# A change to a kernel

A Trainium2 kernel in Tile for eight cores. Each change is traced through the code before it is run; then its result is given, and at the end why.

## The inputs

From the reference program:

~~~python
kernel_name = 'mk_decoder_postln_d1_seqx_r8_076132'
~~~

The reference program's inputs, by name, type and shape, before any split over the cores:

~~~text
x: bfloat16 [16, 56, 256]
ctx_2048: bfloat16 [16, 1500, 256]
L0_attn_w_qkv: bfloat16 [768, 256]
L0_attn_w_out: bfloat16 [256, 256]
L0_attn_w_c1: bfloat16 [64, 256]
L0_attn_w_c2: bfloat16 [1, 64]
L0_xattn_wq: bfloat16 [256, 256]
L0_xattn_bq: bfloat16 [256]
L0_xattn_wkv: bfloat16 [512, 256]
L0_xattn_bkv: bfloat16 [512]
L0_xattn_wp: bfloat16 [256, 256]
L0_xattn_bp: bfloat16 [256]
L0_ffn_gate_w: bfloat16 [256, 8]
L0_ffn_gate_b: bfloat16 [8]
L0_ffn_w1: bfloat16 [8, 256, 1024]
L0_ffn_b1: bfloat16 [8, 1024]
L0_ffn_w2: bfloat16 [8, 1024, 256]
L0_ffn_b2: bfloat16 [8, 256]
~~~

## The kernel

This version passes the check below. Parts that the changes do not touch are left out, as marked.

~~~python
import ml_dtypes
import numpy as np
from concourse import mybir
from concourse.kernels.custom_comms.mesh import tile_mesh_allgather_device
F32 = mybir.dt.float32
BF = mybir.dt.bfloat16
I32 = mybir.dt.int32
I8 = mybir.dt.int8
ALU = mybir.AluOpType
AF = mybir.ActivationFunctionType
AX = mybir.AxisListType
ET = mybir.EngineType
S, D, H, DH = 56, 256, 16, 16
M, MP = 1500, 1504
MT = 12
E, F = 8, 1024
NEG = -1e30
CORES = ("core_a", "core_b", "hbm")
def input_shard_spec():
    return {"x": (CORES, None, None), "ctx_2048": (CORES, None, None)}
def _tables():
    inv_freq = (1.0 / np.float32(10000.0) ** (np.arange(0, DH, 2, dtype=np.float32) / np.float32(DH))).astype(np.float32)
    fr = np.outer(np.arange(S, dtype=np.float32), inv_freq).astype(np.float32)
    emb = np.concatenate([fr, fr], axis=-1)
    cos, sin = np.cos(emb), np.sin(emb)
    sgn = np.where(np.arange(DH) % 2 == 0, -1.0, 1.0).astype(np.float32)
    cosT = np.tile(cos.T, (8, 1))
    sinT = np.tile((sin * sgn[None, :]).T, (8, 1))
    p = np.arange(128)
    hmask = (p[:, None] // DH == np.arange(8)[None, :]).astype(np.float32) * (DH ** -0.5)
    kb = np.zeros((128, 2), np.float32)
# ... lines 32 to 38 stand in the diff
    maskA = np.where(q[None, :] > (p % S)[:, None], NEG, 0.0)
    b = np.concatenate([np.eye(128), maskT, maskA], axis=1).astype(ml_dtypes.bfloat16)
    return f, b
def kernel(tc, ins, outs):
    nc = tc.nc
    out = outs[0]
    x, ctx = ins["x"], ins["ctx_2048"]
    V, A, G, P, SY = nc.vector, nc.scalar, nc.gpsimd, nc.tensor, nc.sync
    with (
        tc.sbuf_pool(name="c", bufs=1) as c,
        tc.sbuf_pool(name="w2", bufs=2) as wk,
        tc.psum_pool(name="psm", bufs=2) as psm,
        tc.psum_pool(name="pso", bufs=1) as pso,
    ):
        scp = {}
        def sc_tile():
            return scp["p"].tile([128, 2, 512], F32, name="sc")
        def hp_tile():
            return scp["p"].tile([128, 8, S], F32, name="hp")[:]
        cache = {}
        def T(shape, dt, name):
            if name not in cache:
                cache[name] = c.tile(shape, dt, name=name)
            return cache[name]
        def bc(ap, axis, shape):
            return ap.unsqueeze(axis).to_broadcast(shape)
        def rows(b):
            return slice(64 * b, 64 * b + S)
        ones = T([128, 128], BF, "ones")
        V.memset(ones[:], 1.0)
        wz = T([128, 512], BF, "wz")
        V.memset(wz[:], 0.0)
# ... lines 71 to 77 stand in the diff
        cT = [T([128, 2, MP], BF, f"cT{b}") for b in range(2)]
        cflat = ctx[:, :, :].rearrange("b m d -> (b m) d")
        xn = T([112, 256], BF, "xn")
        SY.dma_start(out=xn[:], in_=x[:, :, :].rearrange("b s d -> (b s) d"))
        SY.dma_start_transpose(wqkvT[:], ins["L0_attn_w_qkv"][:, :])
        A.dma_start(out=bt[:], in_=nc.inline_tensor(btab, name="btab")[:])
        A.dma_start(out=ft[:], in_=nc.inline_tensor(ftab, name="ftab")[:])
        SY.dma_start_transpose(wkvT[:], ins["L0_xattn_wkv"][:, :])
        SY.dma_start_transpose(cT[0][:], cflat[0:MP, :])
        SY.dma_start_transpose(woT[:], ins["L0_attn_w_out"][:, :])
# ... lines 88 to 101 stand in the diff
        G.dma_start(out=brow[0:1, 0:256], in_=ins["L0_xattn_bq"][:].unsqueeze(0))
        G.dma_start(out=wpn[:], in_=ins["L0_xattn_wp"][:, :].rearrange("(t p) d -> p t d", p=128))
        G.dma_start(out=brow[0:1, 768:1024], in_=ins["L0_xattn_bp"][:].unsqueeze(0))
        G.dma_start(out=brow[0:1, 1024:1032], in_=ins["L0_ffn_gate_b"][:].unsqueeze(0))
        G.dma_start(out=b1r[0:64, :], in_=ins["L0_ffn_b1"][:, :].rearrange("e (t p) -> (e t) p", p=128))
        G.dma_start(out=gw[:], in_=ins["L0_ffn_gate_w"][:, :].rearrange("(k p) e -> p k e", p=128))
        G.dma_start(out=b2t[0:8, :], in_=ins["L0_ffn_b2"][:, :])
        w1 = [T([128, 2, F], BF, f"w1_{e}") for e in range(E)]
        w2 = [T([128, 8, D], BF, f"w2_{e}") for e in range(E)]
        for e in range(E):
            SY.dma_start(out=w1[e][:], in_=ins["L0_ffn_w1"][e, :, :].rearrange("(k p) f -> p k f", p=128))
        for e in range(E):
            SY.dma_start(out=w2[e][:], in_=ins["L0_ffn_w2"][e, :, :].rearrange("(t p) d -> p t d", p=128))
        mhalf = T([128, 1], F32, "mhalf")
        V.memset(mhalf[:], -0.5)
        Pt = [T([128, 8, 2, 64], BF, f"Pt{i}") for i in range(3)]
        for t in Pt:
            V.memset(t[:, :, :, S:64], 1.0)
        vs = T([128, 8, 33], BF, "vs")
        V.memset(vs[:, :, 32:33], 1.0)
        vc = [T([128, MT, 8, 33], BF, f"vc{b}") for b in range(2)]
        for b in range(2):
            V.memset(vc[b][:, :, :, 32:33], 1.0)
        res = T([128, 256], BF, "res")
        V.memset(res[:], 0.0)
        rcs = T([128, 4, 8, 1], F32, "rcs")
        oTc = T([128, 2, 2, 64], BF, "oTc")
        x2T = [T([128, 2, 2, 64], BF, f"x2T{i}") for i in range(2)]
        ysT = T([128, E, 2, 2, 64], BF, "ysT")
        cbT = T([128, 128], BF, "cbT")
        for t in (oTc, *x2T, cbT, ysT):
            G.memset(t[:], 0.0)
        def qsteps(src, t, dst, iv, sc):
            V.tensor_scalar(out=t, in0=src, scalar1=iv, scalar2=127.0, op0=ALU.mult, op1=ALU.min)
            V.tensor_scalar(out=dst, in0=t, scalar1=-127.0, scalar2=sc, op0=ALU.max, op1=ALU.mult)
        def qscale(am, sc, iv):
            V.tensor_scalar(out=sc, in0=am, scalar1=1.0 / 127.0, scalar2=1e-8, op0=ALU.mult, op1=ALU.max)
            V.reciprocal(out=iv, in_=sc)
        def qdq_w(src, nm):
            g = 2
            am, sc, iv = T([128, g], F32, nm + "am"), T([128, g], F32, nm + "sc"), T([128, g], F32, nm + "iv")
            t, dq = T([128, g, 256], I8, nm + "qt"), T([128, g, 256], BF, nm + "dq")
            V.tensor_reduce(out=am[:], in_=src[:], axis=AX.X, op=ALU.max, apply_absolute_value=True)
# ... lines 145 to 156 stand in the diff
            V.bn_stats(out=st[rw], in_=r)
            V.bn_aggr(out=mv[rw], in_=st[rw])
            V.tensor_scalar(out=rs[rw], in0=mv[rw, 1:2], scalar1=1e-5, scalar2=None, op0=ALU.add)
            G.tensor_tensor(out=rs[rw], in0=rs[rw], in1=mhalf[rw], op=ALU.pow)
            for d in o if isinstance(o, tuple) else (o,):
                V.tensor_scalar(out=d, in0=r, scalar1=mv[rw, 0:1], scalar2=rs[rw, 0:1], op0=ALU.subtract, op1=ALU.mult)
        def pv_norm(po, dst, i):
            V.reciprocal(out=rcs[:, i], in_=po[:, :, 32:33])
            for h in range(2):
                r = slice(64 * h, 64 * h + 64)
                V.tensor_tensor(out=dst[r], in0=po[r, :, 16 * h : 16 * h + 16], in1=rcs[r, i].to_broadcast([64, 8, 16]), op=ALU.mult)
        n112 = 2 * S
        def neg_max_diag(mx, nm):
            parts = []
            cur = T([128, 8], F32, nm + "cur")
            V.tensor_scalar(out=cur[0:n112], in0=mx, scalar1=-1.0, scalar2=None, op0=ALU.mult)
            for i in range(2):
                hi = T([128, 8], BF, f"{nm}hi{i}")
                V.tensor_copy(out=hi[0:n112], in_=cur[0:n112])
                if i == 0:
                    V.tensor_tensor(out=cur[0:n112], in0=cur[0:n112], in1=hi[0:n112], op=ALU.subtract)
                dm = T([128, 8, n112], BF, f"{nm}dm{i}")
                V.tensor_tensor(out=dm[0:n112], in0=bc(ident[0:n112, 0:n112], 1, [n112, 8, n112]), in1=bc(hi[0:n112], 2, [n112, 8, n112]), op=ALU.mult)
                parts.append(dm)
            return parts
        def add_shift(dst, parts, h, n, start):
# ... lines 183 to 303 stand in the diff
                for t in (t0, t0 + 1):
                    n = min(128, MP - t * 128)
                    for k in range(2):
                        P.matmul(ps[0:n, t - t0, :], lhsT=cT[b][:, k, t * 128 : t * 128 + n], rhs=wkvT[:, k, 256:512], start=k == 0, stop=k == 1)
                for t in (t0, t0 + 1):
                    n = min(128, MP - t * 128)
                    dst = vc[b][0:n, t, :, 0:32].rearrange("k p (h d) -> k h p d", h=2)
                    src = ps[0:n, t - t0, :].rearrange("k (h p d) -> k h p d", h=2, p=8)
                    if b == 0:
                        A.copy(out=dst, in_=src)
                    else:
                        V.tensor_tensor(out=dst, in0=src, in1=bvb[0:n, :].rearrange("k (h p d) -> k h p d", h=2, p=8), op=ALU.add)
        def shift_parts(b):
            mx3 = T([128, 8, 3], F32, "mx3")
            c0 = 0 if b == 0 else MP - M
            for h in range(2):
                for j in range(4):
                    for ci in range(3):
                        sa = psm.tile([128, 512], F32, name="mm")
                        P.matmul(sa[0:n112, 0:500], lhsT=pair(qc[b][h], j), rhs=kT[b][:, h, c0 + 500 * ci : c0 + 500 * ci + 500], start=True, stop=True)
                        V.tensor_reduce(out=mx3[0:n112, 4 * h + j, ci : ci + 1], in_=sa[0:n112, 0:500], axis=AX.X, op=ALU.max)
            mx = T([128, 8], F32, "mxc")
            V.tensor_reduce(out=mx[0:n112], in_=mx3[0:n112], axis=AX.X, op=ALU.max)
            return neg_max_diag(mx[0:n112], "gs")
        def scores(b, t, parts=None):
            n = min(128, MP - t * 128)
            ps = sc_tile()
            for h in range(2):
                if parts:
                    add_shift(ps[0:n, h, 0:448], parts, h, n, True)
                P.matmul(ps[0:n, h, 0:448], lhsT=kT[b][:, h, t * 128 : t * 128 + n], rhs=qc[b][h][:].rearrange("p h q -> p (h q)"), start=not parts, stop=True, skip_group_check=True)
            return ps
        def exps(b, t, ps):
            n = min(128, MP - t * 128)
            edge = t == (0 if b else MT - 1)
            kw = dict(bias=kbias[0:n, b : b + 1]) if edge else {}
            A.activation(out=Pt[(MT * b + t) % 3][0:n, :, :, 0:S].rearrange("k p h q -> k h p q"), in_=ps[0:n, :, 0:448].rearrange("k h (p q) -> k h p q", q=S), func=AF.Exp, **kw)
        def pv(b, t, po):
            n = min(128, MP - t * 128)
            pt = Pt[(MT * b + t) % 3]
            for p in range(8):
                P.matmul(po[:, p, :], lhsT=pt[0:n, p].rearrange("k h q -> k (h q)"), rhs=vc[b][0:n, t, p], start=t == 0 and p == 0, stop=t == MT - 1, skip_group_check=True)
        def po_tile():
            return pso.tile([128, 8, 33], F32, name="po")
        def chain0(b, po):
            ocb = T([128, 8, 16], F32, f"oc{b}")
            pv_norm(po, ocb, 2 + b)
            oc = ocb[:].rearrange("q p d -> q (p d)")
            if b == 0:
                V.tensor_tensor(out=oc, in0=oc, in1=bvo[:], op=ALU.add)
            am, sc, iv = T([128, 1], F32, f"oam{b}"), T([128, 1], F32, f"osc{b}"), T([128, 1], F32, f"oiv{b}")
            V.tensor_reduce(out=am[:], in_=oc, axis=AX.X, op=ALU.max, apply_absolute_value=True)
            sw = pso.tile([128, 2], F32, name="ch")
            P.matmul(sw[:, 0:1], lhsT=swap, rhs=am[:], start=True, stop=True)
            V.tensor_tensor(out=am[:], in0=am[:], in1=sw[:, 0:1], op=ALU.max)
            qscale(am[:], sc[:], iv[:])
            oq, oi = T([128, 128], BF, f"oq{b}"), T([128, 128], I8, f"oi{b}")
            qsteps(oc, oi[:], oq[:], iv[:], sc[:])
        def chain1(b):
            tp = pso.tile([128, 128], BF, name="ch")
            P.transpose(tp[:], T([128, 128], BF, f"oq{b}")[:], ident)
            V.tensor_copy(out=oTc[:, :, b, :], in_=tp[:].rearrange("p (h q) -> p h q", h=2))
        def chain2(b):
            pr = pso.tile([128, 256], F32, name="ch")
# ... lines 368 to 374 stand in the diff
            V.tensor_tensor(out=xh[1][:], in0=x2[:], in1=xh[0][:], op=ALU.subtract)
        def chain3(b, i):
            tp = pso.tile([128, 2, 128], BF, name="ch")
# ... lines 378 to 385 stand in the diff
            for i in range(4):
                P.matmul(gp[:], lhsT=tok(x2T[i // 2], i % 2), rhs=gw[:, i % 2, :], start=False, stop=i == 3)
            lg, mx, g = T([128, 8], F32, f"lg{b}"), T([128, 8], F32, f"mx{b}"), T([128, 3], F32, f"gt{b}")
            V.tensor_copy(out=lg[:], in_=gp[:])
            V.max(out=mx[:], in_=lg[:])
            V.tensor_tensor(out=g[:, 0:1], in0=mx[:, 0:1], in1=mx[:, 1:2], op=ALU.subtract)
        def gating1(b):
            lg, mx, g = T([128, 8], F32, f"lg{b}"), T([128, 8], F32, f"mx{b}"), T([128, 3], F32, f"gt{b}")
            A.activation(out=g[:, 1:2], in_=g[:, 0:1], func=AF.Tanh, scale=0.5)
            c0, c1, cbb = T([128, 8], F32, f"c0{b}"), T([128, 8], F32, f"c1{b}"), T([128, 8], BF, f"cbb{b}")
            V.tensor_scalar(out=g[:, 2:3], in0=g[:, 1:2], scalar1=-0.5, scalar2=0.5, op0=ALU.mult, op1=ALU.add)
            V.tensor_scalar(out=c0[:], in0=lg[:], scalar1=mx[:, 0:1], scalar2=g[:, 1:2], op0=ALU.is_ge, op1=ALU.mult)
            V.tensor_scalar(out=c1[:], in0=lg[:], scalar1=mx[:, 1:2], scalar2=g[:, 2:3], op0=ALU.is_ge, op1=ALU.mult)
            V.tensor_tensor(out=cbb[:], in0=c0[:], in1=c1[:], op=ALU.add)
        def gating2(b, cp):
            cbb = T([128, 8], BF, f"cbb{b}")
            for e in range(E):
                P.matmul(cp[:, e, :], lhsT=cbb[:, e : e + 1].to_broadcast([128, 128]), rhs=ident[:, rows(b)], start=True, stop=True)
            cB = T([128, 8, S], F32, f"cB{b}")
            A.copy(out=cB[:].rearrange("p e q -> p (e q)"), in_=cp.rearrange("p e q -> p (e q)"))
        def ffn_w1(b, e, hp, pe_bias=False):
            if pe_bias:
                P.matmul(hp, lhsT=b1r[:], rhs=bc(ident[:, 8 * e : 8 * e + 8], 2, [128, 8, S]), start=True, stop=False, skip_group_check=True)
            for f in range(8):
                for k in range(2):
                    P.matmul(hp[:, f, :], lhsT=w1[e][:, k, f * 128 : (f + 1) * 128], rhs=x2T[0][:, k, b, 0:S], start=k == 0 and not pe_bias, stop=k == 1, skip_group_check=True)
            return hp
        def ffn_bias(e, hp):
            ha = T([128, 8, S], F32, f"ha{e % 4}")
            V.tensor_tensor(out=ha[:], in0=hp, in1=bc(b1T[:, 8 * e : 8 * e + 8], 2, [128, 8, S]), op=ALU.add)
            return ha[:]
        def ffn_act(b, e, ha):
            A.activation(out=T([128, 8, S], BF, f"hs{b}{e}")[:], in_=ha, func=AF.Gelu_apprx_tanh)
        GROUPS = ((0, 4), (4, 7), (7, 8))
        def ffn_w2(b, e, yp):
            hs = T([128, 8, S], BF, f"hs{b}{e}")
            i = e - [g0 for g0, g1 in GROUPS if g0 <= e < g1][0]
            for k in range(2):
                for f in range(8):
                    P.matmul(yp[:, i, k, :], lhsT=w2[e][:, f, k * 128 : (k + 1) * 128], rhs=hs[:, f, :], start=f == 0, stop=f == 7)
        def y_tile():
            return psm.tile([128, 4, 2, S], F32, name="mm")
        def ffn_scale(b, g, yp):
            e0, e1 = GROUPS[g]
            cB = T([128, 8, S], F32, f"cB{b}")
            for k in range(2):
                V.tensor_tensor(out=ysT[:, e0:e1, k, b, 0:S], in0=yp[:, 0 : e1 - e0, k, :], in1=cB[:, e0:e1, :], op=ALU.mult)
        def ffn_acc0(b, fp):
            tp = pso.tile([8, 128], BF, name="ch")
            P.transpose(tp[:], T([128, 8], BF, f"cbb{b}")[:], ident)
            V.tensor_copy(out=cbT[0:8, :], in_=tp[:])
            for i in range(2):
                for k in range(2):
                    P.matmul(fp[:, k * 128 : (k + 1) * 128], lhsT=tok(x2T[i], k), rhs=ident, start=i == 0 and k == 0, stop=False, skip_group_check=True)
            P.matmul(fp[:], lhsT=cbT[:], rhs=b2t[:], start=False, stop=False, skip_group_check=True)
        def ffn_acc(b, g, fp):
            e0, e1 = GROUPS[g]
            for e in range(e0, e1):
                for k in range(2):
                    P.matmul(fp[:, k * 128 : (k + 1) * 128], lhsT=tok(ysT[:, e], k), rhs=ident, start=False, stop=e == E - 1, skip_group_check=True)
        def ffn_end(b, fp):
            layernorm(fp[rows(b), :], res[rows(b)], f"l3{b}", rows(b))
        psc = tc.psum_pool(name="psc", bufs=2)
        scp["p"] = psc.__enter__()
# ... lines 450 to 487 stand in the diff
            steps[20].append(lambda: chain3(0, 0))
            steps[21].append(lambda: chain3(0, 1))
            steps[22].append(lambda: gating0(0))
            pos, pss = {}, {}
            for i in range(2):
                pss[i] = scores(0, i)
            for i in range(24):
                b, t = divmod(i, MT)
                exps(b, t, pss[i])
                if i + 2 < 24:
                    pss[i + 2] = scores(*divmod(i + 2, MT))
                if t == 0:
                    pos[b] = po_tile()
                pv(b, t, pos[b])
                for f in steps[i]:
                    f()
            psc.__exit__(None, None, None)
            psh = tc.psum_pool(name="psh", bufs=4)
            scp["p"] = psh.__enter__()
            def w2s(b, e):
                g = [i for i, (e0, e1) in enumerate(GROUPS) if e0 <= e < e1][0]
                if e == GROUPS[g][0]:
                    ys[b, g] = y_tile()
                ffn_w2(b, e, ys[b, g])
                if e == GROUPS[g][1] - 1 and b:
                    ffn_scale(b, g, ys[b, g])
            ys = {}
# ... lines 515 to 555 left out
            fp = pso.tile([128, 256], F32, name="po")
            ffn_acc0(0, fp)
            ffn_acc(0, 0, fp)
            w2s(0, 7)
            ffn_scale(0, 2, ys[0, 2])
            w2s(1, 0)
            ffn_acc(0, 1, fp)
            ffn_acc(0, 2, fp)
            ffn_end(0, fp)
            for e in range(1, 4):
                w2s(1, e)
            fp = hp_tile().rearrange("p f q -> p (f q)")[:, 0:256]
            ffn_acc0(1, fp)
            for e in range(4, 7):
                w2s(1, e)
            ffn_acc(1, 0, fp)
            w2s(1, 7)
            ffn_acc(1, 1, fp)
            ffn_acc(1, 2, fp)
            ffn_end(1, fp)
        ok, okn = T([128, 32], F32, "ok"), T([128, 1], F32, "okn")
        rc = rcs[:].rearrange("p i j o -> p (i j o)")
        onef = T([128, 1], F32, "onef")
        V.memset(onef[:], 1.0)
        V.tensor_scalar(out=ok[:], in0=rc, scalar1=1e-30, scalar2=None, op0=ALU.is_gt)
        V.scalar_tensor_tensor(out=ok[:], in0=rc, scalar=1e20, in1=ok[:], op0=ALU.is_lt, op1=ALU.mult, accum_out=okn[:])
        cnt = pso.tile([1, 1], F32, name="ch")
        P.matmul(cnt[:], lhsT=okn[:], rhs=onef[:], start=True, stop=True)
        flag = T([1, 1], I32, "flag")
        V.tensor_copy(out=flag[:], in_=cnt[:])
# ... lines 586 to 592 stand in the diff
                for t in range(MT):
                    exps(b, t, scores(b, t, parts))
                    pv(b, t, po)
                chain0(b, po)
                chain1(b)
                chain2(b)
                chain3(b, 0)
                chain3(b, 1)
                gating0(b)
                gating1(b)
                gating2(b, y_tile()[:].rearrange("p a k q -> p (a k) q"))
                for e in range(E):
                    ffn_act(b, e, ffn_w1(b, e, y_tile()[:].rearrange("p a k q -> p (a k) q"), True))
                fp = pso.tile([128, 256], F32, name="po")
                ffn_acc0(b, fp)
                for g, (e0, e1) in enumerate(GROUPS):
                    yp = y_tile()
                    for e in range(e0, e1):
                        ffn_w2(b, e, yp)
                    ffn_scale(b, g, yp)
                    ffn_acc(b, g, fp)
                ffn_end(b, fp)
        every = T([128, 8, 256], BF, "every")
        tile_mesh_allgather_device(tc, every[:], res[:], "R p f -> S p R f", replica_groups=[list(range(8))])
        for b in range(2):
            (SY, A)[b].dma_start(out=out[:, :, :].rearrange("(r b) s d -> b s r d", b=2)[b], in_=every[rows(b), :, :])
~~~

## The check

Each version is built for the chip and then run in the instruction-level simulator with its race detector on. The run must end, and the outputs must be finite and agree with the reference within bounds. A version can fail by a data race, a semaphore race, a deadlock, NaN or inf, wrong values, a read of memory that it has not written, or a refusal by the build. The simulator fills memory that was never written with NaN and refuses most reads of bytes that still belong to an earlier tile. Tile gives a tile its slot at its first write; tiles of one tag take their slots in the order in which the code first writes them, while other ready work may be reordered; a deadlock over slots is found when the kernel is built.

## Change 1, to the kernel above

~~~diff
--- before.py
+++ after.py
@@ -32,7 +32,7 @@
     kb[92:96, 0] = NEG
     kb[0:4, 1] = NEG
     swap = (p[:, None] == (p[None, :] + 64) % 128).astype(np.float32)
-    f = np.concatenate([cosT, sinT, hmask, kb, swap, np.eye(128)], axis=1).astype(np.float32)
+    f = np.concatenate([cosT, sinT, hmask, kb, swap], axis=1).astype(np.float32)
     k = p % 64
     q = np.arange(S)
     maskT = np.where((k[:, None] > q[None, :]) | (k[:, None] >= S), NEG, 0.0)
@@ -71,7 +71,7 @@
         ftab, btab = _tables()
         ft = T([128, ftab.shape[1]], F32, "ft")
         bt = T([128, btab.shape[1]], BF, "bt")
-        xT = T([128, 2, 112], BF, "xT")
+        xT = T([128, 2, 2, 64], BF, "xT")
         wqkvT = T([128, 2, 768], BF, "wqkvT")
         wkvT = T([128, 2, 512], BF, "wkvT")
         woT = T([128, 2, 256], BF, "woT")
@@ -88,14 +88,14 @@
         SY.dma_start_transpose(cT[1][:], cflat[2 * M - MP : 2 * M, :])
         ident, maskT, maskA = bt[:, 0:128], bt[:, 128:184], bt[:, 184:240]
         cosT, sinT = ft[:, 0:56], ft[:, 56:112]
-        hmask, kbias, swap, identf = ft[:, 112:120], ft[:, 120:122], ft[:, 122:250], ft[:, 250:378]
+        hmask, kbias, swap = ft[:, 112:120], ft[:, 120:122], ft[:, 122:250]
         brow = T([128, 1032], BF, "brow")
         wqn = T([128, 2, 256], BF, "wqn")
         wpn = T([128, 2, 256], BF, "wpn")
         b1r = T([128, 128], BF, "b1r")
         gw = T([128, 2, 8], BF, "gw")
         b2t = T([128, 256], BF, "b2t")
-        for t in (brow, b1r, b2t):
+        for t in (xT, brow, b1r, b2t):
             V.memset(t[:], 0.0)
         G.dma_start(out=wqn[:], in_=ins["L0_xattn_wq"][:, :].rearrange("(t p) d -> p t d", p=128))
         G.dma_start(out=brow[0:1, 256:768], in_=ins["L0_xattn_bkv"][:].unsqueeze(0))
@@ -145,12 +145,14 @@
             qscale(am[:], sc[:], iv[:])
             for i in range(g):
                 qsteps(src[:, i], t[:, i], dq[:, i], iv[:, i : i + 1], sc[:, i : i + 1])
+        def qdq_w_T(nm, copy):
+            dq = T([128, 2, 256], BF, nm + "dq")
             tp = psm.tile([128, 2, 256], BF, name="mm")
             for k in range(2):
-                for i in range(g):
+                for i in range(2):
                     P.transpose(tp[:, k, i * 128 : (i + 1) * 128], dq[:, i, k * 128 : (k + 1) * 128], ident)
             wT = T([128, 2, 256], BF, nm + "T")
-            A.copy(out=wT[:], in_=tp[:])
+            copy(out=wT[:], in_=tp[:])
             return wT
         def layernorm(r, o, nm, rw):
             st, mv, rs = T([128, 6], F32, nm + "st"), T([128, 2], F32, nm + "mv"), T([128, 1], F32, nm + "rs")
@@ -183,121 +185,132 @@
             for i, dm in enumerate(parts):
                 P.matmul(dst, lhsT=ones[0:n112, 0:n], rhs=dm[0:n112, 4 * h : 4 * h + 4, :].rearrange("k j q -> k (j q)"), start=start and i == 0, stop=False, skip_group_check=True)
         al = slice(0, 128)
+        def tok(t, k):
+            return t[:, k].rearrange("p b q -> p (b q)")
         def pair(qt, j):
             return qt[:, 2 * j : 2 * j + 2, :].rearrange("p j q -> p (j q)")
         rq = T([128, 4, 2, S], BF, "rq")
         qb = [[T([128, 8, S], BF, f"qbs{b}{h}") for h in range(2)] for b in range(2)]
         qc = [[T([128, 8, S], BF, f"qbc{b}{h}") for h in range(2)] for b in range(2)]
-        def self_front():
+        def sf_x():
             xtp = pso.tile([128, 2, 112], BF, name="ch")
             for k in range(2):
                 P.transpose(xtp[:, k, :], xn[:, k * 128 : (k + 1) * 128], ident[0:112, 0:112])
-            V.tensor_copy(out=xT[:], in_=xtp[:])
+            V.tensor_copy(out=xT[:, :, :, 0:S], in_=xtp[:].rearrange("p k (b s) -> p k b s", b=2))
+        def sf_qk():
             qk = sc_tile()
-            wsw = T([128, 2, 512], BF, "wsw")
-            for k in range(2):
-                (V.tensor_copy if k else A.copy)(
-                    out=wsw[:, k].rearrange("p (j t) -> p j t", t=2), in_=wqkvT[:, k, 0:512].rearrange("p (j t) -> p j t", t=2)[:, :, ::-1]
-                )
-            for r in range(2):
+            t1, t2 = T([128, 8, S], F32, "t1"), T([128, 8, S], F32, "t2")
+            for r, (t, tab) in enumerate(((t1, cosT), (t2, sinT))):
                 for g in range(4):
                     for k in range(2):
-                        w = (wsw if r else wqkvT)[:, k, g * 128 : (g + 1) * 128]
-                        P.matmul(qk[:, r, g * 112 : (g + 1) * 112], lhsT=w, rhs=xT[:, k, :], start=k == 0, stop=k == 1)
+                        w = wqkvT[:, k, g * 128 : (g + 1) * 128]
+                        if r:
+                            w = w.rearrange("p (j t) -> p j t", t=2)[:, :, ::-1]
+                        P.matmul(qk[:, r, g * 112 : (g + 1) * 112], lhsT=w, rhs=xT[:, k, :, 0:S], start=k == 0, stop=k == 1)
+                V.tensor_tensor(out=t[:], in0=qk[:, r, 0:448].rearrange("p (g s) -> p g s", s=S), in1=bc(tab, 1, [128, 8, S]), op=ALU.mult)
+            V.tensor_tensor(out=rq[:].rearrange("p g b s -> p (g b) s"), in0=t1[:], in1=t2[:], op=ALU.add)
+            for h in range(2):
+                for b in range(2):
+                    V.tensor_tensor(out=qb[b][h][:], in0=bc(rq[:, h, b, :], 1, [128, 8, S]), in1=bc(hmask, 2, [128, 8, S]), op=ALU.mult)
+        def sf_v():
             vps = pso.tile([128, 512], F32, name="ch")
             for b in range(2):
                 for k in range(2):
-                    P.matmul(vps[rows(b), 0:256], lhsT=xT[:, k, b * S : (b + 1) * S], rhs=wqkvT[:, k, 512:768], start=k == 0, stop=k == 1)
+                    P.matmul(vps[rows(b), 0:256], lhsT=xT[:, k, b, 0:S], rhs=wqkvT[:, k, 512:768], start=k == 0, stop=k == 1)
             for b in range(2):
                 r = rows(b)
                 A.copy(out=vs[r, :, 0:32].rearrange("k p (h d) -> k h p d", h=2), in_=vps[r, 0:256].rearrange("k (h p d) -> k h p d", h=2, p=8))
-            t1 = T([128, 8, S], F32, "t1")
-            t2 = T([128, 8, S], F32, "t2")
-            V.tensor_tensor(out=t1[:], in0=qk[:, 0, 0:448].rearrange("p (g s) -> p g s", s=S), in1=bc(cosT, 1, [128, 8, S]), op=ALU.mult)
-            V.tensor_tensor(out=t2[:], in0=qk[:, 1, 0:448].rearrange("p (g s) -> p g s", s=S), in1=bc(sinT, 1, [128, 8, S]), op=ALU.mult)
-            V.tensor_tensor(out=rq[:].rearrange("p g b s -> p (g b) s"), in0=t1[:], in1=t2[:], op=ALU.add)
-            for h in range(2):
-                for b in range(2):
-                    V.tensor_tensor(out=qb[b][h][:], in0=bc(rq[:, h, b, :], 1, [128, 8, S]), in1=bc(hmask, 2, [128, 8, S]), op=ALU.mult)
-        def self_attn(guard):
-            parts = [None, None]
-            if guard:
-                for b in range(2):
-                    sa = psm.tile([128, 8, S], F32, name="mm")
-                    P.matmul(sa[0:n112], lhsT=ident[0:n112, 0:n112], rhs=bc(maskA[0:n112], 1, [n112, 8, S]), start=True, stop=False, skip_group_check=True)
-                    for h in range(2):
-                        for j in range(4):
-                            P.matmul(sa[0:n112, 4 * h + j, :], lhsT=pair(qb[b][h], j), rhs=rq[:, 2 + h, b, :], start=False, stop=True, skip_group_check=True)
-                    mx = T([128, 8], F32, f"mxs{b}")
-                    V.tensor_reduce(out=mx[0:n112], in_=sa[0:n112], axis=AX.X, op=ALU.max)
+        def sa_max():
+            parts = []
+            for b in range(2):
+                sa = psm.tile([128, 8, S], F32, name="mm")
+                P.matmul(sa[0:n112], lhsT=ident[0:n112, 0:n112], rhs=bc(maskA[0:n112], 1, [n112, 8, S]), start=True, stop=False, skip_group_check=True)
+                for h in range(2):
+                    for j in range(4):
+                        P.matmul(sa[0:n112, 4 * h + j, :], lhsT=pair(qb[b][h], j), rhs=rq[:, 2 + h, b, :], start=False, stop=True, skip_group_check=True)
+                mx = T([128, 8], F32, f"mxs{b}")
+                V.tensor_reduce(out=mx[0:n112], in_=sa[0:n112], axis=AX.X, op=ALU.max)
+                parts.append(neg_max_diag(mx[0:n112], f"gs{b}"))
+            return parts
+        def sa_mask():
             ss = sc_tile()
             for h in range(2):
                 P.matmul(ss[:, h, 0:448].rearrange("k (p q) -> k p q", q=S), lhsT=ident, rhs=bc(maskT, 1, [128, 8, S]), start=True, stop=False, skip_group_check=True)
-            if guard:
-                parts = [neg_max_diag(T([128, 8], F32, f"mxs{b}")[0:n112], f"gs{b}") for b in range(2)]
-            pt = Pt[0]
-            for h in range(2):
-                for b in range(2):
-                    if guard:
-                        add_shift(ss[rows(b), h, 0:448], parts[b], h, S, False)
-                    P.matmul(ss[rows(b), h, 0:448], lhsT=rq[:, 2 + h, b, :], rhs=qb[b][h][:], start=False, stop=True, skip_group_check=True)
-                A.activation(out=pt[:, :, h, 0:S], in_=ss[:, h, 0:448].rearrange("k (p q) -> k p q", q=S), func=AF.Exp)
-            oT = T([128, 2, 2, 64], BF, "oTs")
+            return ss
+        def sa_s(ss, h, parts=None):
+            for b in range(2):
+                if parts:
+                    add_shift(ss[rows(b), h, 0:448], parts[b], h, S, False)
+                P.matmul(ss[rows(b), h, 0:448], lhsT=rq[:, 2 + h, b, :], rhs=qb[b][h][:], start=False, stop=True, skip_group_check=True)
+            A.activation(out=Pt[0][:, :, h, 0:S], in_=ss[:, h, 0:448].rearrange("k (p q) -> k p q", q=S), func=AF.Exp)
+        def sa_pv():
             for b in range(2):
                 po = pso.tile([128, 8, 33], F32, name="ch" if b else "po")
                 r = rows(b)
                 for p in range(8):
-                    P.matmul(po[:, p, :], lhsT=pt[r, p].rearrange("k h q -> k (h q)"), rhs=vs[r, p], start=p == 0, stop=p == 7, skip_group_check=True)
-                on = T([128, 8, 16], BF, f"ons{b}")
-                pv_norm(po, on, b)
+                    P.matmul(po[:, p, :], lhsT=Pt[0][r, p].rearrange("k h q -> k (h q)"), rhs=vs[r, p], start=p == 0, stop=p == 7, skip_group_check=True)
+                pv_norm(po, T([128, 8, 16], BF, f"ons{b}"), b)
+        def sa_r():
+            pr = psm.tile([128, 256], F32, name="mm")
+            for k in range(2):
+                P.matmul(pr[:, k * 128 : (k + 1) * 128], lhsT=tok(xT, k), rhs=ident, start=True, stop=False, skip_group_check=True)
+            return pr
+        def sa_t():
             tp = pso.tile([128, 2, 128], BF, name="ch")
             for b in range(2):
                 P.transpose(tp[:, b, :], T([128, 8, 16], BF, f"ons{b}")[:].rearrange("q p d -> q (p d)"), ident)
+            oT = T([128, 2, 2, 64], BF, "oTs")
             V.tensor_copy(out=oT[:].rearrange("p h b q -> p b h q"), in_=tp[:].rearrange("p b (h q) -> p b h q", h=2))
-            pr = pso.tile([128, 512], F32, name="ch")
-            for h in range(2):
-                P.matmul(pr[:, 0:256], lhsT=oT[:, h].rearrange("p b q -> p (b q)"), rhs=woT[:, h, :], start=h == 0, stop=False, skip_group_check=True)
-            for b in range(2):
+        def sa_o(pr):
+            oT = T([128, 2, 2, 64], BF, "oTs")
+            for h in range(2):
+                P.matmul(pr[:], lhsT=tok(oT, h), rhs=woT[:, h, :], start=False, stop=h == 1, skip_group_check=True)
+            x1 = T([128, 256], F32, "x1")
+            st, mv, rs = T([128, 6], F32, "l1st"), T([128, 2], F32, "l1mv"), T([128, 1], F32, "l1rs")
+            V.bn_stats(out=st[:], in_=pr[:])
+            V.bn_aggr(out=mv[:], in_=st[:])
+            V.tensor_scalar(out=rs[:], in0=mv[:, 1:2], scalar1=1e-5, scalar2=None, op0=ALU.add)
+            G.tensor_tensor(out=rs[:], in0=rs[:], in1=mhalf[:], op=ALU.pow)
+            mm, am, sc, iv = T([128, 2], F32, "xmm"), T([128, 1], F32, "xam"), T([128, 1], F32, "xsc"), T([128, 1], F32, "xiv")
+            for i, op in enumerate((ALU.max, ALU.min)):
+                V.tensor_reduce(out=mm[:, i : i + 1], in_=pr[:], axis=AX.X, op=op)
+            V.tensor_scalar(out=mm[:], in0=mm[:], scalar1=mv[:, 0:1], scalar2=1.0 / 127.0, op0=ALU.subtract, op1=ALU.mult)
+            V.tensor_reduce(out=am[:], in_=mm[:], axis=AX.X, op=ALU.max, apply_absolute_value=True)
+            V.tensor_scalar(out=sc[:], in0=am[:], scalar1=rs[:], scalar2=1e-8, op0=ALU.mult, op1=ALU.max)
+            V.tensor_scalar(out=x1[:], in0=pr[:], scalar1=mv[:, 0:1], scalar2=rs[:], op0=ALU.subtract, op1=ALU.mult)
+            V.reciprocal(out=iv[:], in_=sc[:])
+            xq, x1q = T([128, 256], I8, "xqt"), T([128, 256], BF, "x1q")
+            qsteps(x1[:], xq[:], x1q[:], iv[:], sc[:])
+        def sa_q1():
+            tp = pso.tile([128, 2, 128], BF, name="ch")
+            for k in range(2):
+                P.transpose(tp[:, k, :], T([128, 256], BF, "x1q")[:, k * 128 : (k + 1) * 128], ident)
+            V.tensor_copy(out=T([128, 2, 2, 64], BF, "x1T")[:].rearrange("p k b q -> p k (b q)"), in_=tp[:])
+        def sa_q2():
+            qps = pso.tile([128, 512], F32, name="ch")
+            for h in range(2):
                 for k in range(2):
-                    P.matmul(pr[rows(b), k * 128 : (k + 1) * 128], lhsT=xT[:, k, b * S : (b + 1) * S], rhs=ident, start=False, stop=True, skip_group_check=True)
-            x1 = T([128, 256], F32, "x1")
-            layernorm(pr[:, 0:256], x1[:], "l1", al)
-            am, sc, iv = T([128, 1], F32, "xam"), T([128, 1], F32, "xsc"), T([128, 1], F32, "xiv")
-            V.tensor_reduce(out=am[:], in_=x1[:], axis=AX.X, op=ALU.max, apply_absolute_value=True)
-            qscale(am[:], sc[:], iv[:])
-            xq = T([128, 256], I8, "xqt")
-            x1q = T([128, 256], BF, "x1q")
-            qsteps(x1[:], xq[:], x1q[:], iv[:], sc[:])
-            x1h = T([128, 2, 256], BF, "x1h")
-            x1b = T([128, 256], F32, "x1b")
-            G.tensor_tensor(out=x1b[:], in0=x1[:], in1=bpB[:], op=ALU.add)
+                    P.matmul(qps[:, h * 112 : (h + 1) * 112], lhsT=wqT[:, k, h * 128 : (h + 1) * 128], rhs=T([128, 2, 2, 64], BF, "x1T")[:, k, :, 0:S], start=k == 0, stop=k == 1)
+            for b in range(2):
+                for h in range(2):
+                    q = qps[:, h * 112 + b * S : h * 112 + (b + 1) * S]
+                    V.scalar_tensor_tensor(out=qc[b][h][:], in0=bc(q, 1, [128, 8, S]), scalar=bcol[:, h : h + 1], in1=bc(hmask, 2, [128, 8, S]), op0=ALU.add, op1=ALU.mult)
+        def sa_x1h():
+            x1h, x1b = T([128, 2, 256], BF, "x1h"), T([128, 256], F32, "x1b")
+            G.tensor_tensor(out=x1b[:], in0=T([128, 256], F32, "x1")[:], in1=bpB[:], op=ALU.add)
             G.tensor_copy(out=x1h[:, 0], in_=x1b[:])
             G.tensor_tensor(out=x1h[:, 1], in0=x1b[:], in1=x1h[:, 0], op=ALU.subtract)
-            tp = pso.tile([128, 2, 128], BF, name="ch")
-            for k in range(2):
-                P.transpose(tp[:, k, :], x1q[:, k * 128 : (k + 1) * 128], ident)
-            x1T = T([128, 2, 2, 64], BF, "x1T")
-            V.tensor_copy(out=x1T[:].rearrange("p k b q -> p k (b q)"), in_=tp[:])
-            qps = pso.tile([128, 512], F32, name="ch")
-            for h in range(2):
-                for k in range(2):
-                    P.matmul(qps[:, h * 112 : (h + 1) * 112], lhsT=wqT[:, k, h * 128 : (h + 1) * 128], rhs=x1T[:, k, :, 0:S], start=k == 0, stop=k == 1)
-            qs = T([128, 2, 2, S], BF, "qs")
-            for h in range(2):
-                V.tensor_scalar(out=qs[:, h].rearrange("p b q -> p (b q)"), in0=qps[:, h * 112 : (h + 1) * 112], scalar1=bcol[:, h : h + 1], scalar2=None, op0=ALU.add)
-            for b in range(2):
-                for h in range(2):
-                    V.tensor_tensor(out=qc[b][h][:], in0=bc(qs[:, h, b, :], 1, [128, 8, S]), in1=bc(hmask, 2, [128, 8, S]), op=ALU.mult)
         kT = [T([128, 2, MP], BF, f"kT{b}") for b in range(2)]
-        def k_proj(b):
-            for lo in range(0, MP, 512):
-                n = min(512, MP - lo)
-                ps = sc_tile()
-                for h in range(2):
-                    for k in range(2):
-                        P.matmul(ps[:, h, 0:n], lhsT=wkvT[:, k, h * 128 : (h + 1) * 128], rhs=cT[b][:, k, lo : lo + n], start=k == 0, stop=k == 1)
-                for h in range(2):
-                    A.activation(out=kT[b][:, h, lo : lo + n], in_=ps[:, h, 0:n], func=AF.Identity, bias=bcol[:, 2 + h : 3 + h])
+        def k_half(b, c, h, ps, eng=A):
+            lo = 512 * c
+            n = min(512, MP - lo)
+            for k in range(2):
+                P.matmul(ps[:, 0:n], lhsT=wkvT[:, k, h * 128 : (h + 1) * 128], rhs=cT[b][:, k, lo : lo + n], start=k == 0, stop=k == 1)
+            dst = kT[b][:, h, lo : lo + n]
+            if eng is A:
+                A.activation(out=dst, in_=ps[:, 0:n], func=AF.Identity, bias=bcol[:, 2 + h : 3 + h])
+            else:
+                V.tensor_scalar(out=dst, in0=ps[:, 0:n], scalar1=bcol[:, 2 + h : 3 + h], scalar2=None, op0=ALU.add)
         def v_proj(b, units=range(0, MT, 2)):
             for t0 in units:
                 ps = psm.tile([128, 2, 256], F32, name="mm")
@@ -368,7 +381,7 @@
             for i in range(2):
                 P.matmul(pr[:], lhsT=ident, rhs=T([128, 2, 256], BF, "x1h")[:, i, :], start=i == 0, stop=False)
             for h in range(2):
-                P.matmul(pr[:], lhsT=oTc[:, h].rearrange("p b q -> p (b q)"), rhs=wpT[:, h, :], start=False, stop=h == 1)
+                P.matmul(pr[:], lhsT=oTc[:, h].rearrange("p b q -> p (b q)"), rhs=T([128, 2, 256], BF, "wpT")[:, h, :], start=False, stop=h == 1)
             x2 = T([128, 256], F32, f"x2{b}")
             xh = [T([128, 256], BF, f"xh{b}{i}") for i in range(2)]
             layernorm(pr[:], (xh[0][:], x2[:]), f"l2{b}", al)
@@ -378,8 +391,6 @@
             for k in range(2):
                 P.transpose(tp[:, k, :], T([128, 256], BF, f"xh{b}{i}")[:, k * 128 : (k + 1) * 128], ident)
             V.tensor_copy(out=x2T[i][:, :, b, 0:S], in_=tp[:, :, 64 * b : 64 * b + S])
-        def tok(t, k):
-            return t[:, k].rearrange("p b q -> p (b q)")
         def gating0(b):
             gp = pso.tile([128, 8], F32, name="ch")
             P.matmul(gp[:], lhsT=ones[:], rhs=brow[:, 1024:1032], start=True, stop=False)
@@ -450,38 +461,71 @@
         warm = sc_tile()
         for i in range(7):
             P.matmul(warm[:, i % 2, :], lhsT=ones[:], rhs=wz[:], start=True, stop=True)
-        wqT = qdq_w(wqn, "wq")
-        self_front()
-        bps = psm.tile([128, 512], F32, name="mm")
-        for i in range(4):
-            P.matmul(bps[:, i : i + 1], lhsT=brow[:, i * 128 : (i + 1) * 128], rhs=ones[:, 0:1], start=True, stop=True)
-        P.matmul(bps[:, 128:384], lhsT=ones[:], rhs=brow[:, 512:768], start=True, stop=True)
-        for h in range(2):
-            P.matmul(bps[64 * h : 64 * h + 64, 384:512], lhsT=ones[:, 0:64], rhs=brow[:, 512 + 128 * h : 640 + 128 * h], start=True, stop=True)
-        bcol, bvb = T([128, 4], F32, "bcol"), T([128, 256], F32, "bvb")
-        A.copy(out=bcol[:], in_=bps[:, 0:4])
-        A.copy(out=bvb[:], in_=bps[:, 128:384])
-        bvo, bpB = T([128, 128], F32, "bvo"), T([128, 256], F32, "bpB")
-        A.copy(out=bvo[:], in_=bps[:, 384:512])
-        bps = psm.tile([128, 256], F32, name="mm")
-        P.matmul(bps[:], lhsT=ones[:], rhs=brow[:, 768:1024], start=True, stop=True)
-        A.copy(out=bpB[:], in_=bps[:])
-        self_attn(False)
-        k_proj(0)
-        wpT = qdq_w(wpn, "wp")
-        b1p = psm.tile([128, 128], BF, name="mm")
-        P.transpose(b1p[:], b1r[:], ident)
-        b1T = T([128, 64], F32, "b1T")
-        A.copy(out=b1T[:], in_=b1p[:, 0:64])
-        v_proj(0)
-        k_proj(1)
         with tc.manual_schedule(engines={ET.Activation, ET.PE}):
+            def warmers(n):
+                t = psm.tile([128, 512], F32, name="mm")
+                for i in range(n):
+                    P.matmul(t[:], lhsT=ones[:], rhs=wz[:], start=True, stop=True)
+            sf_x()
+            sf_qk()
+            ss = sa_mask()
+            sf_v()
+            qdq_w(wqn, "wq")
+            bps = psm.tile([128, 512], F32, name="mm")
+            for i in range(4):
+                P.matmul(bps[:, i : i + 1], lhsT=brow[:, i * 128 : (i + 1) * 128], rhs=ones[:, 0:1], start=True, stop=True)
+            P.matmul(bps[:, 128:384], lhsT=ones[:], rhs=brow[:, 512:768], start=True, stop=True)
+            for h in range(2):
+                P.matmul(bps[64 * h : 64 * h + 64, 384:512], lhsT=ones[:, 0:64], rhs=brow[:, 512 + 128 * h : 640 + 128 * h], start=True, stop=True)
+            bcol, bvb = T([128, 4], F32, "bcol"), T([128, 256], F32, "bvb")
+            A.copy(out=bcol[:], in_=bps[:, 0:4])
+            A.copy(out=bvb[:], in_=bps[:, 128:384])
+            bvo, bpB = T([128, 128], F32, "bvo"), T([128, 256], F32, "bpB")
+            A.copy(out=bvo[:], in_=bps[:, 384:512])
+            wqT = qdq_w_T("wq", A.copy)
+            warmers(6)
+            sa_s(ss, 0)
+            warmers(2)
+            sa_s(ss, 1)
+            ps = sc_tile()
+            k_half(0, 0, 0, ps[:, 0])
+            sa_pv()
+            k_half(0, 0, 1, ps[:, 1])
+            ps = sc_tile()
+            k_half(0, 1, 0, ps[:, 0])
+            pr = sa_r()
+            sa_t()
+            k_half(0, 1, 1, ps[:, 1])
+            sa_o(pr)
+            ps = sc_tile()
+            for h in range(2):
+                k_half(0, 2, h, ps[:, h])
+            v_proj(0, (0, 2, 4, 6))
+            sa_q1()
+            v_proj(0, (8,))
+            sa_q2()
+            v_proj(0, (10,))
+            ps = sc_tile()
+            for h in range(2):
+                k_half(1, 0, h, ps[:, h])
+            bps = psm.tile([128, 256], F32, name="mm")
+            P.matmul(bps[:], lhsT=ones[:], rhs=brow[:, 768:1024], start=True, stop=True)
+            V.tensor_copy(out=bpB[:], in_=bps[:])
+            sa_x1h()
+            b1p = psm.tile([128, 128], BF, name="mm")
+            P.transpose(b1p[:], b1r[:], ident)
+            b1T = T([128, 64], F32, "b1T")
+            V.tensor_copy(out=b1T[:], in_=b1p[:, 0:64])
             steps = {i: [] for i in range(24)}
+            for i in range(4):
+                steps[2 * i + 1].append(lambda i=i: k_half(1, 1 + i // 2, i % 2, psm.tile([128, 512], F32, name="mm"), V))
             for i in range(6):
-                steps[2 * i].append(lambda i=i: v_proj(1, [2 * i]))
+                steps[2 * i + 9].append(lambda i=i: v_proj(1, [2 * i]))
+            steps[2].append(lambda: qdq_w(wpn, "wp"))
             ha = {}
             def w1s(b, e, **kw):
                 ha[b, e] = ffn_w1(b, e, **kw)
+            steps[8].append(lambda: qdq_w_T("wp", V.tensor_copy))
             steps[13].append(lambda: chain0(0, pos[0]))
             steps[15].append(lambda: chain1(0))
             steps[16].append(lambda: chain2(0))
@@ -586,7 +630,17 @@
         good = nc.values_load(flag[:], min_val=0, max_val=4096)
         psh.__exit__(None, None, None)
         with tc.If(good < 4096), tc.psum_pool(name="psf", bufs=2) as scp["p"]:
-            self_attn(True)
+            parts = sa_max()
+            ss = sa_mask()
+            for h in range(2):
+                sa_s(ss, h, parts)
+            sa_pv()
+            pr = sa_r()
+            sa_t()
+            sa_o(pr)
+            sa_q1()
+            sa_q2()
+            sa_x1h()
             for b in range(2):
                 parts = shift_parts(b)
                 po = po_tile()
~~~

### Trace

1. The hunks in order.
 - Tables: `np.eye(128)` leaves `f`, and `identf` goes; `kbias` stays at 120:122, `swap` at 122:250.
 - `xT` becomes `[128, 2, 2, 64]` BF and joins a V memset.
 - `qdq_w` is split: the transposes and copy move to `qdq_w_T(nm, copy)`, tag `mm`.
 - `self_front`/`self_attn`/`k_proj` become `sf_*`, `sa_*`, `k_half`. `wsw` and `qs` go; `pr` moves from tag `ch` to `mm`.
 - `chain2` reads `T(..., "wpT")`; `tok` moves up.
 - The preamble moves into `manual_schedule`, with warmers; the `steps` are redistributed.
 - The fallback under `tc.If` calls the new pieces.

2. Tables. `ft` is sized from `ftab.shape[1]`: 56+56+8+2+128 = 250 columns, and `swap` ends at 250. No printed line reads `identf`; lines 515 to 555 are left out. This closes on the printed part.

3. `xT`. The memset writes all 256 columns per partition, then `V.tensor_copy(out=xT[:, :, :, 0:S], ...)` writes 2x2x56 values from `xtp` viewed as `p k (b s)`, also 2x2x56. Columns 56:64 hold 0 before `tok(xT, k)` reads them. Both writes are on V and Tile orders them. Written in full.

4. `sf_qk`. For r=1, `w.rearrange("p (j t) -> p j t", t=2)[:, :, ::-1]` gives `lhsT` of `[128, 64, 2]` with steps 2 and -1: column 2j+t reads 2j+1-t, exactly what `wsw` held. Is such a stationary operand legal? The other printed `lhsT` operands are two-dimensional, but the Trainium skill describes an operand as a start with step and count pairs, up to 4-D, so the hardware has room for it; a builder check is not shown. A small doubt stays. `rhs=xT[:, k, :, 0:S]` is 2x56 = 112 columns, matching `g * 112`. Banks: `qk[:, 0]` and `qk[:, 1]` are one 2 KiB bank each, so V reading r=0 while PE writes r=1 touches different banks.

5. PSUM space and slots. `sc` takes 2 slots of 2 banks, `mm` 2, `po` 1, `ch` 1: 8 of 8. `sc` order: `warm` 0, `qk` 1, `ss` 0, first `k_half` pair 1, second 0, third 1, `k_half(1,0)` 0. Does any tile wait on later PE work? The first `k_half` pair needs `qk`, freed by the V products. The second needs `ss`, freed by the h=1 Exp, issued earlier on Activation. `mm`: `bps`, `tp`, warmers(6), warmers(2), `pr`, then `v_proj`. Warmers need `bps` freed by `A.copy` of `bvo`, issued earlier; `pr` needs warmers(6) only. While `pr` is open, `sa_t` uses `ch` and `k_half` uses `sc`. `ch`: `xtp`, `vps`, `po` for b=1, `tp`, the q1 `tp`, `qps`, each read by an earlier-written V or A line. No cycle appears.

6. `sa_mask`/`sa_s`. The start=True mask matmul covers all 128 partitions of each bank; the score matmuls go on with start=False and no other start=True falls in that bank. Exp on h=0 reads a different bank from the h=1 matmuls. The sums stand.

7. `k_half` and the steps. Slots 1, 3, 5, 7 call (1,1,0), (1,1,1), (1,2,0), (1,2,1); with n = 512 then 480, `kT[1]` is complete by step 7. `scores(1, 0)` is issued at i=10. `v_proj(1, [2i])` runs at steps 9, 11, ..., 19: t=0,1 at 9 against `pv` at i=12; t=4 at 13 against 16; t=10 at 19 against 22. `qdq_w(wpn)` at 2, `qdq_w_T("wp")` at 8 writes `wpT`, `chain2(0)` at 16 reads that cached name. All precede their readers.

8. `sa_q2` and `sa_o` operands. `scalar_tensor_tensor` takes one PSUM tensor, `bc(q, ...)`, with SBUF `hmask` and pointer scalar `bcol`; all start at partition 0. Since (q + b) times mask was the former two-step result, only a rounding goes. In `sa_o`, subtracting the mean from max and min, taking the larger magnitude, then multiplying by `rs` equals max|x1|/127, because `rs` is positive. GpSimd touches SBUF only. These hold.

9. `sa_r`, the new residual seed. For k=0, 1: `P.matmul(pr[:, k * 128 : (k + 1) * 128], lhsT=tok(xT, k), rhs=ident, start=True, stop=False, skip_group_check=True)`. `pr` is `[128, 256]` F32, 1024 bytes, so both halves lie in one 2 KiB bank and all four quadrants. Does the second start=True disturb the first half? By the Trainium skill's PSUM page, a first-matmul flag clears the written bits over the whole bank times the quadrants written, leaving the data. Walk:
 - k=0: bits cleared; columns 0:128 get x and their bits set.
 - k=1: bits of the whole bank cleared, 0:128 included; columns 128:256 get x and their bits set.
 - `sa_o`, h=0: `P.matmul(pr[:], ..., start=False, ...)`. Columns 128:256 have the bit set and add; columns 0:128 have it clear, so the product overwrites x.
 - h=1 adds on both halves.
 
 Thus columns 0:128 end as the attention projection alone, columns 128:256 as x plus projection. Could something set the bits of 0:128 in between? Between `sa_r` and `sa_o` PE runs `sa_t` into `ch` and `k_half` into `sc`, other banks; V and A writes do not change the bits. Nothing restores them.

10. Sibling code confirms the hazard: `ffn_acc0` uses `start=i == 0 and k == 0`, and `pv` uses `t == 0 and p == 0`. The old code here began the group with one start=True matmul over `pr[:, 0:256]` and added x with start=False. `skip_group_check=True` on the new lines asks for the group check to be skipped.

11. Reach. `pr` feeds `bn_stats` and x1; x1 feeds the quantised query, and through `x1b` and `x1h` the residual of `chain2`. Losing x in half of the 256 features for every token changes the layernorm and everything after it. All values stay finite: pad rows have Pt = 1 and nonzero sums, and 1e-5 guards the variance. The fallback calls the same `sa_r`, so it cannot mend it.

12. Weighing. The fault in step 9 is fixed by PE program order on every schedule and needs no race; the remaining doubt is a build refusal of the three-dimensional stationary operand in step 4. Slots, banks and first writes close. The forecast is finite but wrong outputs, from the lost residual half.

Verdict before the run: it gives wrong values (chance of passing: 4 in 100).

### Result

The version was refused by the build.

~~~text
AssertionError: matmul: the stationary operand (lhsT) lowers to [[1536, 128], [2, 64], [-1, 2]], which must be a [K, M] pattern with exactly one free dimension (got 3 dims including the partition dim); slice or rearrange lhsT so its free dims merge (the compiler back end: "RHS AP can only have one free dimension")
~~~

## Trying a fix

The message refuses an `lhsT` whose free part keeps two dimensions, `[2, 64]` and `[-1, 2]`; 1536 is the row of `wqkvT`, 2 x 768. It comes from `w.rearrange("p (j t) -> p j t", t=2)[:, :, ::-1]` in `sf_qk` at r=1: the order 1, 0, 3, 2 has no single step, so nothing merges. The change set this off by dropping `wsw`; step 4 only doubted it. A repair can supply the swapped columns contiguously. Splitting by parity would put the products on other output partitions than `cosT` and `rq` expect, so the two copies into `wsw` return. The other changed `lhsT` views merge to one free dimension. The build stopped before step 9's fault, which is mended too: the second `start=True` in `sa_r` clears the bits of columns 0:128, so `sa_o` overwrites x there.

~~~diff
--- before.py
+++ after.py
@@ -201,10 +201,13 @@
             qk = sc_tile()
             t1, t2 = T([128, 8, S], F32, "t1"), T([128, 8, S], F32, "t2")
+            wsw = T([128, 2, 512], BF, "wsw")
+            for k in range(2):
+                (V.tensor_copy if k else A.copy)(
+                    out=wsw[:, k].rearrange("p (j t) -> p j t", t=2), in_=wqkvT[:, k, 0:512].rearrange("p (j t) -> p j t", t=2)[:, :, ::-1]
+                )
             for r, (t, tab) in enumerate(((t1, cosT), (t2, sinT))):
                 for g in range(4):
                     for k in range(2):
-                        w = wqkvT[:, k, g * 128 : (g + 1) * 128]
-                        if r:
-                            w = w.rearrange("p (j t) -> p j t", t=2)[:, :, ::-1]
+                        w = (wsw if r else wqkvT)[:, k, g * 128 : (g + 1) * 128]
                         P.matmul(qk[:, r, g * 112 : (g + 1) * 112], lhsT=w, rhs=xT[:, k, :, 0:S], start=k == 0, stop=k == 1)
                 V.tensor_tensor(out=t[:], in0=qk[:, r, 0:448].rearrange("p (g s) -> p g s", s=S), in1=bc(tab, 1, [128, 8, S]), op=ALU.mult)
@@ -254,5 +257,5 @@
             pr = psm.tile([128, 256], F32, name="mm")
             for k in range(2):
-                P.matmul(pr[:, k * 128 : (k + 1) * 128], lhsT=tok(xT, k), rhs=ident, start=True, stop=False, skip_group_check=True)
+                P.matmul(pr[:, k * 128 : (k + 1) * 128], lhsT=tok(xT, k), rhs=ident, start=k == 0, stop=False, skip_group_check=True)
             return pr
         def sa_t():
~~~

Every slice of `wsw` has one free dimension of step 1. With `start=k == 0`, the second half finds its bits clear and overwrites, and both halves keep their bits for `sa_o`. `wsw` adds 2048 bytes per partition, less than the removed `qs` and the 512 bytes cut from `ft` plus the old `wsw` took. Its `A.copy` waits only on a load, so no cycle follows. The risk left is a hidden fault in the reordered preamble. Chance of passing: 84 in 100.

The patched version passed the check.

The run confirms that the build takes the one-run `lhsT` and that outputs agree with the reference; the patched version was not run on a chip. For the check, the patch cures the refusal. It gives up one part of the change, the removal of `wsw`, so one copy on V and one on A come back before the r=1 matmuls. The `start=k == 0` hunk was not tested alone.

## Why change 1 failed

The deciding rule comes from the message: a stationary operand is a `[K, M]` pattern with one free dimension. Before the change, only the copies into `wsw` read the reversed view, and the matmuls took one run of 128 columns.

The second fault, which no run showed, has its rule in the PSUM page of the Trainium skill: `start=True` clears the bits of the whole bank in the quadrants written. Before the change, one start over `pr[:, 0:256]` opened the sum.

On a chip. The build refuses this version, so no program exists and nothing reaches a chip.

The trace in hindsight. Step 4 stood at the right line and let it go. It checked that the columns match `wsw`, then took the general tensor layout, "up to 4-D, so the hardware has room for it", to cover the stationary operand without a check, and kept only a small doubt.

The printed code gave a strong hint. The removed block paid two copies, one on V and one on A, just to write `wsw`. The other printed stationary operands have one free dimension as they stand (a run, or the step-0 broadcast of `cbb`) or merge into one, as in `tok` and in `pair`. The exact rule stands only in the message. Step 12 then left the refusal as a remaining doubt, though the build comes before any value.

Steps 9 to 11 trace a second fault, which this build never reached. It follows from the PSUM page; its effect here was not run. The patched version does not have it, since it writes `start=k == 0`.

To carry over. When a change drops a staging copy and hands its rearranged view straight to a matmul as `lhsT`, write out the view's steps and counts and see whether the free dims merge into one. A view accepted as the input of a vector copy may still be refused as a stationary operand.
